# Output stage: ordering between the Vector and Pool engines around the double-buffered layernorm statistics

A Trainium2 kernel in raw Bass, reviewed for correctness before it was run.

## The reference

~~~python
import numpy as np
import jax
import jax.numpy as jnp
def _softmax(x, axis=-1):
    return jax.nn.softmax(x, axis=axis)
def _gelu(x):
    return jax.nn.gelu(x, approximate=True)
def _silu(x):
    return jax.nn.silu(x)
def _sigmoid(x):
    return jax.nn.sigmoid(x)
def _layernorm(x, axis=-1, eps=1e-05):
    m = jnp.mean(x, axis=axis, keepdims=True)
    v = jnp.var(x, axis=axis, keepdims=True)
    return (x - m) / jnp.sqrt(v + eps)
def _scatter_add(tgt, idx, src, axis=0):
    return tgt.at[idx].add(src)
def _segment_sum(src, seg, n):
    return jax.ops.segment_sum(src, seg, n)
kernel_name = 'mk_gnn_ffn_d1_gnn_r32_2986a3'
def setup_inputs(seed: int=0):
    np.random.seed(seed)
    _w = jnp.asarray
    def _rec_inputs():
        import jax
        import jax.numpy as jnp
        _gk = jax.random.key(seed)
        x = -0.0001126 + 1 * jax.random.normal(jax.random.fold_in(_gk, 1), (10000, 768), jnp.float32)
        src = jax.random.randint(jax.random.fold_in(_gk, 2), (10000,), 0, 10000, jnp.int32)
        dst = jax.random.randint(jax.random.fold_in(_gk, 3), (10000,), 0, 10000, jnp.int32)
        _o = jnp.argsort(dst, stable=True)
        src = src[_o]
        dst = dst[_o]
        return (x, src, dst)
    x, src, dst = _rec_inputs()
    def _L0_gnn_setup():
        import jax, jax.numpy as jnp
        import numpy as np
        N_NODES = 10000
        N_EDGES = 2500
        IN_DIM, HID, OUT_DIM, HEADS = (768, 512, 768, 4)
        NEG_SLOPE = 0.2
        def _gat_layer(x, src, dst, W, a_src, a_dst, b, heads, d_out, concat):
            N = x.shape[0]
            h = (x @ W).reshape(N, heads, d_out)
            as_n = jnp.einsum('nhd,hd->nh', h, a_src)
            ad_n = jnp.einsum('nhd,hd->nh', h, a_dst)
            e = jax.nn.leaky_relu(as_n[src] + ad_n[dst], NEG_SLOPE)
            e_max = jax.lax.stop_gradient(jax.ops.segment_max(e, dst, num_segments=N))
            ex = jnp.exp(e - e_max[dst])
            denom = jax.ops.segment_sum(ex, dst, num_segments=N)
            alpha = ex / (denom[dst] + 1e-16)
            msg = alpha[:, :, None] * h[src]
            out = jax.ops.segment_sum(msg, dst, num_segments=N)
            out = out.reshape(N, heads * d_out) if concat else out.mean(axis=1)
            return out + b
        key = jax.random.key(seed)
        ks = jax.random.split(key, 10)
        g = 0.05
        return {'x': jax.random.normal(ks[0], (N_NODES, IN_DIM), jnp.float32), 'edge_index': jax.random.randint(ks[1], (2, N_EDGES), 0, N_NODES, jnp.int64), 'W1': jax.random.normal(ks[2], (IN_DIM, HEADS * HID), jnp.float32) * g, 'a1_src': jax.random.normal(ks[3], (HEADS, HID), jnp.float32) * g, 'a1_dst': jax.random.normal(ks[4], (HEADS, HID), jnp.float32) * g, 'b1': jnp.zeros((HEADS * HID,), jnp.float32), 'W2': jax.random.normal(ks[5], (HEADS * HID, OUT_DIM), jnp.float32) * g, 'a2_src': jax.random.normal(ks[6], (1, OUT_DIM), jnp.float32) * g, 'a2_dst': jax.random.normal(ks[7], (1, OUT_DIM), jnp.float32) * g, 'b2': jnp.zeros((OUT_DIM,), jnp.float32)}
    _L0_gnn_all = _L0_gnn_setup()
    _L0_gnn_in = {k: v for k, v in _L0_gnn_all.items() if k in ('W1', 'a1_src', 'a1_dst', 'b1', 'W2', 'a2_src', 'a2_dst', 'b2')}
    del _L0_gnn_all
    def _L0_ffn_setup():
        import math
        import jax, jax.numpy as jnp
        import numpy as np
        EMBED_CHOICES = [384, 576, 768]
        RATIO_CHOICES = [2, 3, 4]
        E_MAX = 768
        H_MAX = 96
        def new_gelu(x):
            c = math.sqrt(2.0 / math.pi)
            return 0.5 * x * (1.0 + jnp.tanh(c * (x + 0.044715 * x * x * x)))
        def _mixed_coeffs(alpha_e, alpha_r):
            h_idx = jnp.arange(H_MAX)
            d_idx = jnp.arange(E_MAX)
            C0 = jnp.zeros((H_MAX, E_MAX), jnp.float32)
            c0b = jnp.zeros((H_MAX,), jnp.float32)
            C1 = jnp.zeros((E_MAX, H_MAX), jnp.float32)
            c1b = jnp.zeros((E_MAX,), jnp.float32)
            for i, e in enumerate(EMBED_CHOICES):
                m_in = (d_idx < e).astype(jnp.float32)
                for j, r in enumerate(RATIO_CHOICES):
                    a = alpha_e[i] * alpha_r[j]
                    m_out = (h_idx < r * e).astype(jnp.float32)
                    C0 = C0 + a * (m_out[:, None] * m_in[None, :])
                    c0b = c0b + a * m_out
                    C1 = C1 + a * (m_in[:, None] * m_out[None, :])
                    c1b = c1b + a * m_in
            return (C0, c0b, C1, c1b)
        key = jax.random.key(seed)
        ks = jax.random.split(key, 6)
        x = jax.random.normal(ks[0], (8, 64, E_MAX), jnp.float32)
        w_fc = jax.random.normal(ks[1], (H_MAX, E_MAX), jnp.float32) * 0.02
        b_fc = jnp.zeros((H_MAX,), jnp.float32)
        w_proj = jax.random.normal(ks[2], (E_MAX, H_MAX), jnp.float32) * 0.02
        b_proj = jnp.zeros((E_MAX,), jnp.float32)
        alpha_e = jax.nn.softmax(jax.random.normal(ks[3], (3,), jnp.float32))
        alpha_r = jax.nn.softmax(jax.random.normal(ks[4], (3,), jnp.float32))
        return {'x': x, 'w_fc': w_fc, 'b_fc': b_fc, 'w_proj': w_proj, 'b_proj': b_proj, 'alpha_e': alpha_e, 'alpha_r': alpha_r}
    _L0_ffn_all = _L0_ffn_setup()
    _L0_ffn_in = {k: v for k, v in _L0_ffn_all.items() if k in ('w_fc', 'b_fc', 'w_proj', 'b_proj', 'alpha_e', 'alpha_r')}
    del _L0_ffn_all
    return {'x': x, 'src': src, 'dst': dst, 'L0_gnn_W1': _L0_gnn_in['W1'], 'L0_gnn_a1_src': _L0_gnn_in['a1_src'], 'L0_gnn_a1_dst': _L0_gnn_in['a1_dst'], 'L0_gnn_b1': _L0_gnn_in['b1'], 'L0_gnn_W2': _L0_gnn_in['W2'], 'L0_gnn_a2_src': _L0_gnn_in['a2_src'], 'L0_gnn_a2_dst': _L0_gnn_in['a2_dst'], 'L0_gnn_b2': _L0_gnn_in['b2'], 'L0_ffn_w_fc': _L0_ffn_in['w_fc'], 'L0_ffn_b_fc': _L0_ffn_in['b_fc'], 'L0_ffn_w_proj': _L0_ffn_in['w_proj'], 'L0_ffn_b_proj': _L0_ffn_in['b_proj'], 'L0_ffn_alpha_e': _L0_ffn_in['alpha_e'], 'L0_ffn_alpha_r': _L0_ffn_in['alpha_r']}
def reference(x, src, dst, L0_gnn_W1, L0_gnn_a1_src, L0_gnn_a1_dst, L0_gnn_b1, L0_gnn_W2, L0_gnn_a2_src, L0_gnn_a2_dst, L0_gnn_b2, L0_ffn_w_fc, L0_ffn_b_fc, L0_ffn_w_proj, L0_ffn_b_proj, L0_ffn_alpha_e, L0_ffn_alpha_r):
    import jax
    import jax.numpy as jnp
    def _L0_gnn_ref(x, edge_index, W1, a1_src, a1_dst, b1, W2, a2_src, a2_dst, b2):
        import jax, jax.numpy as jnp
        import numpy as np
        N_NODES = 10000
        N_EDGES = 2500
        IN_DIM, HID, OUT_DIM, HEADS = (768, 512, 768, 4)
        NEG_SLOPE = 0.2
        def _gat_layer(x, src, dst, W, a_src, a_dst, b, heads, d_out, concat):
            N = x.shape[0]
            h = (x @ W).reshape(N, heads, d_out)
            as_n = jnp.einsum('nhd,hd->nh', h, a_src)
            ad_n = jnp.einsum('nhd,hd->nh', h, a_dst)
            e = jax.nn.leaky_relu(as_n[src] + ad_n[dst], NEG_SLOPE)
            e_max = jax.lax.stop_gradient(jax.ops.segment_max(e, dst, num_segments=N))
            ex = jnp.exp(e - e_max[dst])
            denom = jax.ops.segment_sum(ex, dst, num_segments=N)
            alpha = ex / (denom[dst] + 1e-16)
            msg = alpha[:, :, None] * h[src]
            out = jax.ops.segment_sum(msg, dst, num_segments=N)
            out = out.reshape(N, heads * d_out) if concat else out.mean(axis=1)
            return out + b
        N = x.shape[0]
        loops = jnp.arange(N, dtype=edge_index.dtype)
        src = jnp.concatenate([edge_index[0], loops])
        dst = jnp.concatenate([edge_index[1], loops])
        h = _gat_layer(x, src, dst, W1, a1_src, a1_dst, b1, HEADS, HID, True)
        h = jax.nn.elu(h)
        out = _gat_layer(h, src, dst, W2, a2_src, a2_dst, b2, 1, OUT_DIM, False)
        return out
    def _L0_ffn_ref(x, w_fc, b_fc, w_proj, b_proj, alpha_e, alpha_r):
        import math
        import jax, jax.numpy as jnp
        import numpy as np
        EMBED_CHOICES = [384, 576, 768]
        RATIO_CHOICES = [2, 3, 4]
        E_MAX = 768
        H_MAX = 96
        def new_gelu(x):
            c = math.sqrt(2.0 / math.pi)
            return 0.5 * x * (1.0 + jnp.tanh(c * (x + 0.044715 * x * x * x)))
        def _mixed_coeffs(alpha_e, alpha_r):
            h_idx = jnp.arange(H_MAX)
            d_idx = jnp.arange(E_MAX)
            C0 = jnp.zeros((H_MAX, E_MAX), jnp.float32)
            c0b = jnp.zeros((H_MAX,), jnp.float32)
            C1 = jnp.zeros((E_MAX, H_MAX), jnp.float32)
            c1b = jnp.zeros((E_MAX,), jnp.float32)
            for i, e in enumerate(EMBED_CHOICES):
                m_in = (d_idx < e).astype(jnp.float32)
                for j, r in enumerate(RATIO_CHOICES):
                    a = alpha_e[i] * alpha_r[j]
                    m_out = (h_idx < r * e).astype(jnp.float32)
                    C0 = C0 + a * (m_out[:, None] * m_in[None, :])
                    c0b = c0b + a * m_out
                    C1 = C1 + a * (m_in[:, None] * m_out[None, :])
                    c1b = c1b + a * m_in
            return (C0, c0b, C1, c1b)
        C0, c0b, C1, c1b = _mixed_coeffs(alpha_e, alpha_r)
        W0 = w_fc * C0
        b0 = b_fc * c0b
        h = jnp.einsum('bte,he->bth', x, W0) + b0
        h = new_gelu(h)
        W1 = w_proj * C1
        b1 = b_proj * c1b
        out = jnp.einsum('bth,eh->bte', h, W1) + b1
        return out
    edge_index = jnp.stack([src, dst])
    x = x + _L0_gnn_ref(_layernorm(x, axis=-1), edge_index, L0_gnn_W1, L0_gnn_a1_src, L0_gnn_a1_dst, L0_gnn_b1, L0_gnn_W2, L0_gnn_a2_src, L0_gnn_a2_dst, L0_gnn_b2)
    x = x + _L0_ffn_ref(_layernorm(x, axis=-1)[None], L0_ffn_w_fc, L0_ffn_b_fc, L0_ffn_w_proj, L0_ffn_b_proj, L0_ffn_alpha_e, L0_ffn_alpha_r)[0]
    return x
_drawn_inputs = setup_inputs
def setup_inputs(seed=0):
    import zlib
    import numpy as np
    out = dict(_drawn_inputs(seed))
    spreads = {'L0_gnn_b1': (0.0, 0.1),
     'L0_gnn_b2': (0.0, 0.1),
     'L0_ffn_b_fc': (0.0, 0.1),
     'L0_ffn_b_proj': (0.0, 0.1)}
    factors = {}
    for name, (base, spread) in spreads.items():
        noise = np.random.default_rng([zlib.crc32(name.encode()), seed]).standard_normal(out[name].shape)
        drawn = base * np.exp(spread * noise) if base else spread * noise
        out[name] = jnp.asarray(drawn.astype(out[name].dtype))
    for name, factor in factors.items():
        out[name] = (out[name] * factor).astype(out[name].dtype)
    return out
~~~

## The kernel before

This version failed with a data race:

~~~text
RaceCondition: Single-core race (core 0)
WRITE(out_nm) without proper synchronization with prior op READ(out_nm) which is Pool instruction #607, but this WRITE is only synchronized with Pool instructions through #597.
Prior Instruction I-12937 :  PL TensorTensor wait:S[out_newton]>=6 out=[dt.float32@out_shift_set:[[2, 100], [1, 1]]] in=[dt.float32@out_nm_set:[[2, 100], [1, 1]], dt.float32@out_rstd_set:[[2, 100], [1, 1]]] op=AluOpType.mult  update:S[out_norm_ready]++1
Current Instruction I-14032 : DVE TensorScalarPtr wait:S[out_chain]>=9 out=[dt.float32@out_nm_set:[[2, 100], [1, 1]]] in=[dt.float32@out_mv_set:[[4, 100], [1, 1]], -1] op0=AluOpType.mult reverse0=False op1=AluOpType.bypass reverse1=False apply_transpose=False is_tensor_scalar_addr=False is_scalar_tensor_tensor=False is_tensor_tensor_scan=False negate_second_output=False 
~~~

Parts that the change does not touch are left out, as marked.

~~~python
from contextlib import ExitStack
import numpy as np
import concourse.bass as bass
from concourse import mybir
ALU = mybir.AluOpType
ACT = mybir.ActivationFunctionType
AX = mybir.AxisListType
F32 = mybir.dt.float32
F16 = mybir.dt.float16
I32 = mybir.dt.int32
N = 10000
E = 10000
D = 768
HEADS, HID = 4, 512
DH = HEADS * HID
F = 96
DC = D // 128
KC = DH // 128
EP, EC = 125, 80
SN = 500
NS = N // SN
TN = 125
NT = SN // TN
WN = 50
NW = N // WN
WPS = SN // WN
WE = 128 - WN
XE = 64
REC = 12
MAX_CHUNKS = E // XE + 1
PAD = 128
OT = 100
OE = 128
NO = N // OT
# ... lines 35 to 40 left out
TABLE = LAYER2.chunks + LAYER2.count + 1
FAR = 1.0e6
LOW = -1.0e30
SX = 2.0 ** 11
SA = 2.0 ** 14
W2C = D + 4
W2 = D + 2
EPS = 1e-5
# ... lines 49 to 59 left out
class Mem:
# ... lines 61 to 66 left out
    def sb(self, name, shape, dt=F32):
        return self.ctx.enter_context(self.nc.sbuf_tensor(f"{self.tag}_{name}", shape, dt))
    def ps(self, name, shape, dt=F32):
        return self.ctx.enter_context(self.nc.psum_tensor(f"{self.tag}_{name}", shape, dt))
    def sem(self, name):
        self.sems.append(self.nc.alloc_semaphore(f"{self.tag}_{name}"))
# ... lines 73 to 76 left out
def persistent(nc, ctx, c):
    c.ident = ctx.enter_context(nc.sbuf_tensor("ident", [128, 128], F32))
    c.ones = ctx.enter_context(nc.sbuf_tensor("ones", [128, 128], F32))
    c.table = ctx.enter_context(nc.sbuf_tensor("table", [1, TABLE], I32))
def layer_weights(nc, ctx, c):
    c.b1 = ctx.enter_context(nc.sbuf_tensor("b1c", [128, KC], F32))
    c.b1s = ctx.enter_context(nc.sbuf_tensor("b1s", [128, KC], F32))
    c.scale = ctx.enter_context(nc.sbuf_tensor("scale", [128, 16], F32))
    c.w1h, c.w1l = (ctx.enter_context(nc.sbuf_tensor(n, [128, DC, DH], F16)) for n in ("w1h", "w1l"))
    c.w2h, c.w2l = (ctx.enter_context(nc.sbuf_tensor(n, [128, KC, W2C], F16)) for n in ("w2h", "w2l"))
# ... lines 87 to 99 left out
NB = 4
NJ = NS // NB
POOL_LOWS = (1, 3)
def stage_normalise(nc, c, io, dr):
    with ExitStack() as ctx:
# ... lines 105 to 132 left out
        VECTOR_LOWS = [t for t in range(NT) if t not in POOL_LOWS]
# ... lines 134 to 196 left out
        def _(dve):
            PER = 2 * NT + NT + 4
# ... lines 199 to 325 left out
class Weights:
    PIECES = 4
# ... lines 328 to 464 left out
def stage_softmax(nc, c, io, table, rec, heads, extra=None, tag="sm"):
    H = heads
# ... lines 467 to 616 left out
ROWS_CHUNK, MASKS_CHUNK, WEIGHTS_CHUNK = 4, 5, 12
STEPS = NT * KC
XPER = 19
AT_STEP = {1 + 6 * i: i for i in range(WPS)}
# ... lines 621 to 1108 left out
GT = 10
NG = NO // GT
AHEAD = 2
X_AHEAD = 4
HB = 5
AB = 5
LOOKS = 5
ROWS_AT, LOOKS_AT, WEIGHTS_AT, REST_AT = 3, 4, 7, 9
LOADS = 3
PREP = 7
CUBE = float(np.sqrt(0.044715))
GELU_C = float(np.sqrt(2.0 / np.pi))
EMBEDS = (384, 576, D)
PARTS = (slice(0, EMBEDS[0]), slice(EMBEDS[0], EMBEDS[1]), slice(EMBEDS[1], EMBEDS[2]))
assert F <= 2 * EMBEDS[0]
def stage_output(nc, c, io, dr):
    with ExitStack() as ctx:
# ... lines 1126 to 1149 left out
        g = m.sb("g", [F + 1, 2, OT])
        pa = m.ps("pa", [128, 1024])
        po = m.ps("po", [128, 1024])
        pt = m.ps("pt", [128, 2, 512])
        look = m.ps("look", [OT, GT, 2])
        hid = m.ps("hid", [F, OT])
        sems = ("par_in", "turned_w", "w_ready", "init", "posed", "slots_in", "idx_ready", "mask_ready",
                "looked", "weights_ready", "att_ready", "agg_done", "x2_ready", "ve_ready", "norm_ready", "newton", "xn_ready",
                "turned", "xt_ready", "h_done", "u_ready", "t_ready", "th_ready", "g_ready", "o_done", "o_ready",
                "own_added", "chain", "setup", "gelu", "prep", "bias_in", "held", "paused")
        (par_in, turned_w, w_ready, init, posed, slots_in, idx_ready, mask_ready, looked, weights_ready,
         att_ready, agg_done, x2_ready, ve_ready, norm_ready, newton, xn_ready, turned, xt_ready, h_done, u_ready, t_ready,
         th_ready, g_ready, o_done, o_ready, own_added, chain, setup, gelu, prep, bias_in, held, paused) = (
             m.sem(n) for n in sems)
        gathered = [m.sem(f"gathered{b}") for b in range(GT)]
        x_in = [m.sem(f"x_in{j}") for j in range(GT)]
        x_out = [m.sem(f"x_out{j}") for j in range(GT)]
        own_in = [m.sem(f"own_in{j}") for j in range(HB)]
        block = ctx.enter_context(nc.Block())
        TILES = NO
        FIRST, LAST = -AHEAD, TILES + 3
        def schedule(eng, iteration):
            for t in range(FIRST, GT):
                iteration(t // GT, t % GT)
            with eng.Fori(1, NG - 2) as grp:
                for j in range(GT):
                    iteration(grp, j)
            for t in range((NG - 2) * GT, LAST + 1):
                iteration(t // GT, t % GT)
        def tile_at(grp, j, ahead):
            at = j + ahead
            there, t = grp + at // GT, GT * grp + at
            return t, at % GT, there, (0 <= t < TILES if isinstance(t, int) else True)
        def beyond(t, n):
            return t >= n if isinstance(t, int) else True
        def looks(j):
            at = LOOKS * (j - LOOKS_AT)
            return range(at, at + LOOKS) if 0 <= at < GT else range(0)
        def next_group(grp):
            return 0 <= grp < NG - 1 if isinstance(grp, int) else True
        @block.sync
        def _(sp):
            row = lambda name: io[name].rearrange("(a d) -> a d", a=1)
            sp.dma_start(ae[:], row("alpha_e").broadcast_to([128, 3])).then_inc(par_in, 16)
            sp.dma_start(ar[:], row("alpha_r").broadcast_to([128, 3])).then_inc(par_in, 16)
            sp.dma_start(wfc[:], io["w_fc"]).then_inc(par_in, 16)
            sp.dma_start(wpr[:], io["w_proj"].rearrange("(k p) f -> p k f", p=128)).then_inc(par_in, 16)
            sp.dma_start(b0[:], io["b_fc"].rearrange("(p a) -> p a", a=1)).then_inc(par_in, 16)
            sp.dma_start(bp[:], row("b_proj")).then_inc(par_in, 16)
            def load_slots(grp, windows):
                for i in windows:
                    load_records(sp, c, LAYER2, dr.rec2, slots, slots_in, GT * grp + i, i)
            def load_rows(t, at, there):
                if beyond(t, GT):
                    sp.wait_ge(x_out[at], 32 * there)
                for lo, hi in row_parts(OT):
                    sp.dma_start(x[lo:hi, at], dr.x1[bass.ds(OT * t + lo, hi - lo), :]).then_inc(x_in[at], 16)
                if beyond(t, HB):
                    sp.wait_ge(own_added, t + 1 - HB)
                for lo, hi in row_parts(OT):
                    sp.dma_start(own[lo:hi, at % HB], dr.h2[bass.ds(OT * t + lo, hi - lo), :]).then_inc(own_in[at % HB], 16)
            def iteration(grp, j):
                t, at, there, ok = tile_at(grp, j, X_AHEAD)
                if ok:
                    load_rows(t, at, there)
                part = (j - WEIGHTS_AT - 1) % GT
                of = grp + 2 if j > WEIGHTS_AT else grp + 1
                if part < LOADS and (not isinstance(of, int) or 1 <= of < NG):
                    sp.wait_ge(weights_ready, of)
                    load_slots(of, range(GT * part // LOADS, GT * (part + 1) // LOADS))
                t, at, there, ok = tile_at(grp, j, -4)
                if ok:
                    sp.wait_ge(o_ready, t + 1)
                    for lo, hi in row_parts(OT):
                        sp.dma_start(dr.out[bass.ds(OT * t + lo, hi - lo), :], x[lo:hi, at]).then_inc(x_out[at], 16)
            sp.wait_ge(init, 2)
            load_slots(0, range(GT // 2))
            for at in range(X_AHEAD - AHEAD):
                load_rows(at, at, 0)
            sp.wait_ge(w_ready, 2)
            sp.dma_start(w1[F:F + 1, :], bp[:]).then_inc(bias_in, 16)
            schedule(sp, iteration)
            for j in range(GT):
                sp.wait_ge(x_out[j], 32 * NG)
        @block.gpsimd
        def _(pool):
            def hold(sem, value):
                pool.wait_ge(sem, value)
                pool.sem_inc(held, 1)
            nc.gpsimd.iota(posi[:], pattern=[[1, OT]], base=0, channel_multiplier=0).then_inc(posed, 1)
            nc.gpsimd.memset(power[:], -0.5).then_inc(posed, 1)
            nc.gpsimd.memset(onehalf[:], 1.5).then_inc(posed, 1)
            nc.gpsimd.memset(rows[:], 0.0).then_inc(posed, 1)
            pool.wait_ge(posed, 4)
            def iteration(grp, j):
                t, at, there, ok = tile_at(grp, j, AHEAD)
                if ok:
                    if at % (GT // 2) == 0:
                        hold(idx_ready, 2 * there + 1 + at // (GT // 2))
                    if beyond(t, GT):
                        hold(agg_done, t + 1 - GT)
                    nc.gpsimd.indirect_dma_start(
                        rows[:, at, :], None, dr.h2[:, :], bass.IndirectOffsetOnAxis(ap=idx_now[:, at:at + 1], axis=0),
                        bounds_check=N - 1, oob_is_err=False).then_inc(gathered[at], 16)
                t, at, there, ok = tile_at(grp, j, 0)
                if ok:
                    rough_, sq_, ve_, rstd_ = (a[:, at % 2:at % 2 + 1] for a in (rough, sq, ve, rstd))
                    nw = Chain(pool, newton, 6 * t)
                    pool.wait_ge(ve_ready, t + 1)
                    nw.link(nc.gpsimd.tensor_tensor(rough_, ve_, power[:], ALU.pow))
                    nw.link(nc.gpsimd.tensor_tensor(sq_, rough_, rough_, ALU.mult))
                    nw.link(nc.gpsimd.tensor_tensor(sq_, sq_, ve_, ALU.mult))
                    nw.link(nc.gpsimd.tensor_tensor(sq_, sq_, power[:], ALU.mult))
                    nw.link(nc.gpsimd.tensor_tensor(sq_, sq_, onehalf[:], ALU.add))
                    if beyond(t, 2):
                        pool.wait_ge(xn_ready, t - 1)
                    nw.link(nc.gpsimd.tensor_tensor(rstd_, rough_, sq_, ALU.mult))
                    nc.gpsimd.tensor_tensor(shift[:, at % 2:at % 2 + 1], nm[:, at % 2:at % 2 + 1], rstd_, ALU.mult)\
                        .then_inc(norm_ready, 1)
            schedule(pool, iteration)
        @block.vector
        def _(dve):
            ch = Chain(dve, setup)
            ch.put(nc.vector.memset(slots[:], 0.0))
            for i in range(GT):
                ch.put(nc.vector.memset(woff[:, i:i + 1], float(-OT * i)))
            ch.put(nc.vector.memset(w1[:], 0.0))
            ch.link(nc.vector.memset(g[:], 1.0))
            nc.vector.memset(mask[:], 0.0).then_inc(init, 1)
            nc.vector.memset(far[:], 0.0).then_inc(init, 1)
            dve.wait_ge(posed, 1)
            ch.link(nc.vector.tensor_copy(pos[:], posi[:]))
            dve.wait_ge(par_in, 16 * 6)
            ch.link(nc.vector.tensor_scalar(pairs[:], ae[:], ar[:, 0:1], None, ALU.mult))
            for n in (1, 2):
                ch.link(nc.vector.scalar_tensor_tensor(out=pairs[:], in0=ae[:], scalar=ar[:, n:n + 1], in1=pairs[:],
                                                       op0=ALU.mult, op1=ALU.add))
            ch.link(nc.vector.tensor_copy(coef[:, 2:3], pairs[:, 2:3]))
            for n in (1, 0):
                ch.link(nc.vector.tensor_tensor(coef[:, n:n + 1], pairs[:, n:n + 1], coef[:, n + 1:n + 2], ALU.add))
            for n, part in enumerate(PARTS):
                ch.put(nc.vector.tensor_scalar(wfc[:, part], wfc[:, part], coef[0:F, n:n + 1], None, ALU.mult))
                ch.put(nc.vector.tensor_scalar(bp[:, part], bp[:, part], coef[0:1, n:n + 1], None, ALU.mult))
            ch.link(nc.vector.tensor_scalar(b0[:], b0[:], coef[0:F, 0:1], None, ALU.mult))
            ch.link(nc.vector.tensor_scalar(b0s[:], b0[:], CUBE, None, ALU.mult))
            nc.vector.memset(th[:], 0.0).then_inc(w_ready, 1)
            nc.vector.memset(u2[:], 0.0).then_inc(w_ready, 1)
            dve.wait_ge(turned_w, 1)
            ch.put(nc.vector.tensor_copy(w0[:].rearrange("p (a k) f -> p a k f", a=2),
                                         pt[:, :, 0:3 * 128].rearrange("p a (k f) -> p a k f", k=3)[:, :, :, 0:F]))
            ch.link(nc.vector.tensor_copy(w1[0:F, :], po[0:F, 0:D]))
            for n, part in enumerate(PARTS):
                ch.put(nc.vector.tensor_scalar(w1[0:F, part], w1[0:F, part], coef[0:F, n:n + 1], 0.5, ALU.mult, ALU.mult))
            ch.wait()
            nc.vector.memset(stats[:], 0.0).then_inc(w_ready, 1)
            def slot_math(grp):
                qc = Chain(dve, prep, PREP * grp)
                dve.wait_ge(slots_in, 16 * GT * (grp + 1))
                qc.link(nc.vector.tensor_tensor(rel[:], slots[:, :, 9], woff[:], ALU.add))
                qc.put(nc.vector.tensor_scalar(woff[:], woff[:], float(-OT * GT), None, ALU.add))
                qc.link(nc.vector.tensor_scalar(far[:], rel[:], float(OT), FAR, ALU.is_ge, ALU.mult))
                qc.link(nc.vector.tensor_tensor(idx[:], slots[:, :, 10], far[:], ALU.add))
            def window_mask(grp, i):
                nc.vector.tensor_scalar(mask[:, i], pos[:], rel[:, i:i + 1], None, ALU.is_equal).then_inc(mask_ready, 1)
            def weights(grp):
                qc = Chain(dve, prep, PREP * grp + 4)
                dve.wait_ge(looked, GT * (grp + 1))
                qc.put(nc.vector.tensor_copy(w_now[:], slots[:, :, 0]))
                qc.put(nc.vector.tensor_copy(rel_now[:], rel[:]))
                qc.link(nc.vector.tensor_scalar(has[:], look[:, :, 1], -1.0, 1.0, ALU.mult, ALU.add))
                nc.vector.tensor_tensor(w_own[:], has[:], look[:, :, 0], ALU.add).then_inc(weights_ready, 1)
                rows_now(grp, 0)
                dve.wait_ge(weights_ready, grp + 1)
            def rows_now(grp, half):
                at = range(GT // 2 * half, GT // 2 * half + GT // 2)
                if not isinstance(grp, int) or grp:
                    for b in at:
                        dve.wait_ge(gathered[b], 16 * grp)
                at = slice(at.start, at.stop)
                nc.vector.tensor_copy(idx_now[:, at], idx[:, at]).then_inc(idx_ready, 1)
            def spread(t, at):
                if beyond(t, AB):
                    dve.wait_ge(agg_done, t + 1 - AB)
                nc.vector.tensor_scalar(att[:, at % AB], pos[:], rel_now[:, at:at + 1], w_now[:, at:at + 1],
                                        ALU.is_equal, ALU.mult).then_inc(att_ready, 1)
            def iteration(grp, j):
                t, at, _, ok = tile_at(grp, j, 0)
                b = at % 2
                col = slice(b, b + 1)
                lc = Chain(dve, chain, 3 * t)
                if ok:
                    dve.wait_ge(agg_done, t + 1)
                    dve.wait_ge(own_added, t + 1)
                    nc.vector.tensor_tensor(x[:, at], x[:, at], pa[0:OT, 0:D], ALU.add).then_inc(x2_ready, 1)
                    dve.wait_ge(x2_ready, t + 1)
                    for half in range(2):
                        lc.put(nc.vector.bn_stats(stats[:, b, half], x[:, at, half * (D // 2):(half + 1) * (D // 2)]))
                    lc.wait()
                    nc.vector.memset(spare[:], 0.0)
                    lc.link(nc.vector.bn_aggr(mv[:, b], stats[:, b].rearrange("p a b -> p (a b)")))
                    nc.vector.tensor_scalar(nm[:, col], mv[:, b, 0:1], -1.0, None, ALU.mult)
                    nc.vector.tensor_scalar(ve[:, col], mv[:, b, 1:2], EPS, None, ALU.add).then_inc(ve_ready, 1)
                    assert lc.n == 3, lc.n
                if next_group(grp):
                    if j == ROWS_AT:
                        slot_math(grp + 1)
                    for i in looks(j):
                        window_mask(grp + 1, i)
                t2, at2, there2, ok2 = tile_at(grp, j, AHEAD)
                if ok2:
                    spread(t2, at2)
                    dve.wait_ge(x_in[at2], 32 * (there2 + 1))
                    dve.wait_ge(own_in[at2 % HB], 32 * (2 * there2 + at2 // HB + 1))
                    nc.vector.scalar_tensor_tensor(out=x[:, at2], in0=own[:, at2 % HB], scalar=w_own[:, at2:at2 + 1],
                                                   in1=x[:, at2], op0=ALU.mult, op1=ALU.add).then_inc(own_added, 1)
                if next_group(grp) and j == WEIGHTS_AT:
                    weights(grp + 1)
                if next_group(grp) and j == REST_AT:
                    rows_now(grp + 1, 1)
                tg, ag, _, okg = tile_at(grp, j, -3)
                gb = ag % 2
                if okg:
                    dve.wait_ge(u_ready, 2 * (tg + 1))
                    nc.vector.scalar_tensor_tensor(out=u2[:, gb], in0=u2[:, gb], scalar=1.0, in1=u[:, gb], op0=ALU.add,
                                                   op1=ALU.mult).then_inc(t_ready, 1)
                tf, af, _, okf = tile_at(grp, j, -4)
                if okf:
                    dve.wait_ge(o_done, tf + 1)
                    nc.vector.tensor_tensor(x[:, af], x[:, af], po[0:OT, 0:D], ALU.add).then_inc(o_ready, 1)
                if okg:
                    dve.wait_ge(th_ready, tg + 1)
                    nc.vector.scalar_tensor_tensor(out=g[0:F, gb], in0=th[:, gb], scalar=1.0, in1=u[:, gb], op0=ALU.add,
                                                   op1=ALU.mult).then_inc(g_ready, 1)
            slot_math(0)
            for i in range(GT):
                window_mask(0, i)
            weights(0)
            rows_now(0, 1)
            schedule(dve, iteration)
        @block.scalar
        def _(act):
            act.wait_ge(init, 2)
            for i in range(GT // 2, GT):
                load_records(act, c, LAYER2, dr.rec2, slots, slots_in, i, i)
            act.wait_ge(w_ready, 2)
            def iteration(grp, j):
                tg, ag, _, okg = tile_at(grp, j, -3)
                if okg:
                    act.wait_ge(t_ready, tg + 1)
                    nc.scalar.activation(th[:, ag % 2], u2[:, ag % 2], ACT.Tanh, scale=GELU_C).then_inc(th_ready, 1)
                t, at, _, ok = tile_at(grp, j, -1)
                if ok:
                    act.wait_ge(turned, t + 1)
                    if beyond(t, 2):
                        act.wait_ge(h_done, t - 1)
                    nc.scalar.activation(xt[:, at % 2].rearrange("p (a k) n -> p a k n", a=2),
                                         pt[:, :, 0:3 * 128].rearrange("p a (k n) -> p a k n", k=3)[:, :, :, 0:OT], ACT.Copy)\
                        .then_inc(xt_ready, 1)
                th_, ah_, _, okh = tile_at(grp, j, -2)
                if okh:
                    act.wait_ge(h_done, th_ + 1)
                    if beyond(th_, 2):
                        act.wait_ge(g_ready, th_ - 1)
                    hb = ah_ % 2
                    nc.scalar.activation(u[:, hb], hid[:], ACT.Identity, bias=b0[:]).then_inc(u_ready, 1)
                    nc.scalar.activation(u2[:, hb], hid[:], ACT.Square, bias=b0s[:], scale=CUBE).then_inc(u_ready, 1)
                t, at, _, ok = tile_at(grp, j, 0)
                if ok:
                    act.wait_ge(norm_ready, t + 1)
                    if beyond(t, 2):
                        act.wait_ge(turned, t - 1)
                    b = at % 2
                    nc.scalar.activation(xn[:, b], x[:, at], ACT.Identity, bias=shift[:, b:b + 1], scale=rstd[:, b:b + 1])\
                        .then_inc(xn_ready, 1)
            schedule(act, iteration)
        @block.tensor
        def _(pe):
            pe.wait_ge(w_ready, 2)
            for k in range(DC):
                pe.transpose(pt[:, k // 3, 128 * (k % 3):128 * (k % 3) + F], wfc[:, 128 * k:128 * k + 128], c.ident[0:F, 0:F])
            for k in range(DC):
                ins = pe.transpose(po[0:F, 128 * k:128 * k + 128], wpr[:, k], c.ident[:])
            ins.then_inc(turned_w, 1)
            def look_up(grp, i):
                pe.wait_ge(mask_ready, GT * grp + i + 1)
                pe.matmul(look[:, i], mask[:, i], slots[:, i, 4:9:4], start=True, stop=True).then_inc(looked, 1)
            for i in range(GT):
                look_up(0, i)
            pe.wait_ge(w_ready, 3)
            pe.wait_ge(bias_in, 16)
            def iteration(grp, j):
                t, at, there, ok = tile_at(grp, j, 1)
                if ok:
                    pe.wait_ge(att_ready, t + 1)
                    if beyond(t, 1):
                        pe.wait_ge(x2_ready, t)
                    pe.wait_ge(gathered[at], 16 * (there + 1))
                    pe.matmul(pa[0:OT, 0:512], att[:, at % AB], rows[:, at, 0:512], start=True, stop=True)
                    pe.matmul(pa[0:OT, 512:D], att[:, at % AB], rows[:, at, 512:D], start=True, stop=True)\
                        .then_inc(agg_done, 1)
                t, at, _, ok = tile_at(grp, j, -1)
                if ok:
                    pe.wait_ge(xn_ready, t + 1)
                    if beyond(t, 1):
                        pe.wait_ge(xt_ready, t)
                    for k in range(DC):
                        ins = pe.transpose(pt[:, k // 3, 128 * (k % 3):128 * (k % 3) + OT], xn[:, at % 2, 128 * k:128 * k + 128],
                                           c.ident[0:OT, 0:OT])
                    ins.then_inc(turned, 1)
                t, at, _, ok = tile_at(grp, j, -2)
                if ok:
                    pe.wait_ge(xt_ready, t + 1)
                    if beyond(t, 1):
                        pe.wait_ge(u_ready, 2 * t)
                    for k in range(DC):
                        ins = pe.matmul(hid[:], w0[:, k], xt[:, at % 2, k], start=(k == 0), stop=(k == DC - 1))
                    ins.then_inc(h_done, 1)
                t, at, _, ok = tile_at(grp, j, -3)
                if ok:
                    pe.wait_ge(g_ready, t + 1)
                    if beyond(t, 1):
                        pe.wait_ge(o_ready, t)
                    pe.matmul(po[0:OT, 0:512], g[:, at % 2], w1[:, 0:512], start=True, stop=True)
                    pe.matmul(po[0:OT, 512:D], g[:, at % 2], w1[:, 512:D], start=True, stop=True).then_inc(o_done, 1)
                if next_group(grp):
                    if j == LOOKS_AT:
                        pe.wait_ge(weights_ready, grp + 1)
                    for i in looks(j):
                        look_up(grp + 1, i)
            schedule(pe, iteration)
class Names:
    pass
def build(nc, ins, out):
    io = {name.removeprefix("L0_gnn_").removeprefix("L0_ffn_"): ap for name, ap in ins.items()}
    dr, c = Names(), Names()
    dr.out = out
    dr.parts = nc.dram_tensor("parts", [N, 2 * D], F16).ap()
    dr.logit1, dr.logit2 = nc.dram_tensor("logit1", [N, 2 * HEADS], F32).ap(), nc.dram_tensor("logit2", [N, 2], F32).ap()
    dr.rec1, dr.rec2 = (nc.dram_tensor(f"rec{n}", [E + PAD, REC], F32).ap() for n in (1, 2))
    dr.h2, dr.x1 = nc.dram_tensor("h2", [N, D], F32).ap(), nc.dram_tensor("x1", [N, D], F32).ap()
    with ExitStack() as ctx:
        persistent(nc, ctx, c)
        stage_constants(nc, c)
        stage_normalise(nc, c, io, dr)
        with ExitStack() as big:
            layer_weights(nc, big, c)
            stage_softmax(nc, c, io, dr.logit1, dr.rec1, HEADS, extra=Weights, tag="sm1")
            stage_layers(nc, c, io, dr)
        stage_softmax(nc, c, io, dr.logit2, dr.rec2, 1, tag="sm2")
        stage_extra_rows(nc, c, io, dr)
        stage_output(nc, c, io, dr)
def kernel(**inputs):
    import concourse.bacc as bacc
    from concourse.bass_utils import run_bass_kernel_spmd
    nc = bacc.Bacc("TRN2", target_bir_lowering=False, num_devices=1)
    arrays, ins = {}, {}
    for name, value in inputs.items():
        a = np.ascontiguousarray(value)
        arrays[f"in_{name}_dram"] = a
        ins[name] = nc.dram_tensor(f"in_{name}_dram", a.shape, mybir.dt.from_np(a.dtype), kind="ExternalInput").ap()
    out = nc.dram_tensor("out_0_dram", [N, D], F32, kind="ExternalOutput").ap()
    build(nc, ins, out)
    r = run_bass_kernel_spmd(nc, [arrays], core_ids=[0])
    return r.results[0]["out_0_dram"]
~~~

## The change

In the output stage the Vector engine writes the negated mean `nm` and the variance plus epsilon `ve` into two alternating columns, and Pool turns them into `rstd` and `shift`. The change makes the Vector engine wait, from the third tile on, until Pool has finished the tile that last used the same column. It uses `norm_ready`, which Pool already raises once per tile on the instruction that reads `nm`. The wait sits after the statistics are aggregated, so that work can still overlap with Pool.

~~~diff
--- before.py
+++ after.py
@@ -1346,8 +1346,10 @@
                         lc.put(nc.vector.bn_stats(stats[:, b, half], x[:, at, half * (D // 2):(half + 1) * (D // 2)]))
                     lc.wait()
                     nc.vector.memset(spare[:], 0.0)
                     lc.link(nc.vector.bn_aggr(mv[:, b], stats[:, b].rearrange("p a b -> p (a b)")))
+                    if beyond(t, 2):
+                        dve.wait_ge(norm_ready, t - 1)
                     nc.vector.tensor_scalar(nm[:, col], mv[:, b, 0:1], -1.0, None, ALU.mult)
                     nc.vector.tensor_scalar(ve[:, col], mv[:, b, 1:2], EPS, None, ALU.add).then_inc(ve_ready, 1)
                     assert lc.n == 3, lc.n
                 if next_group(grp):
~~~

## The check

The check is the build for the chip, then a run in the instruction-level simulator with its race detector on. The run must end, and the outputs must be finite and agree with the reference within bounds. The ways it can end:

A. it passes
B. a data race: two accesses to the same memory (SBUF, PSUM or DRAM) that nothing orders, a PSUM bank conflict among them
C. a semaphore race: a wait that different increments can meet, or an increment or clear that is not ordered with a wait and can change what the wait sees
D. deadlock or hang: instructions wait on each other for ever, whether the build finds the cycle, the simulator stops, or the run times out
E. NaN or inf turns up in an output or on the way
F. wrong values: finite, but they differ from the reference by more than the check allows
G. a read of memory that was never written or still holds another tile's data, or an access out of bounds
H. the build refuses the kernel: no space, an operand or instruction that the hardware rules do not allow, or a check of the builder such as low-precision accumulation
I. the chip stops the program with an error

## The review, before the run

**The reported race.** `nm` and `ve` have two columns, chosen by `b = at % 2`. GT is 10, so the parity stays right across groups and tile t reuses the column of tile t-2. Pool's last read of `nm` is the `shift` product, which carries `.then_inc(norm_ready, 1)`.

The new line is `dve.wait_ge(norm_ready, t - 1)`.
- At t=2 it waits for 1, which is the `shift` of tile 0, the exact read in the report.
- At t=3 it waits for 2, which is tile 1.
- Only Pool raises `norm_ready`, once per tile and in order, so no other increment can satisfy the wait.

**`ve`.** It is written after the same wait. Pool's reads of `ve` are in the `newton` chain, and `shift` follows that chain's sixth link, so they are covered.

**Why only early tiles raced.** From t=4 the previous Vector iteration has waited on `th_ready`. That places ACT past `act.wait_ge(norm_ready, t + 1)` for tile t-2. Tiles 2 and 3 have no such path because `okg` is still false. The new wait covers every t ≥ 2.

**Deadlock.** Vector iteration t now needs Pool iteration t-2 to finish. That iteration needs:
- `ve_ready` ≥ t-1, from Vector iteration t-2;
- the gather of tile t, whose `idx_ready` comes from `rows_now` at Vector iteration t-3 (half 0) or t-6 (half 1);
- `agg_done` ≥ t-9;
- `xn_ready` ≥ t-3, from ACT iteration t-4, which needs Vector and PE work of iteration t-4 or earlier.

Nothing points forward, so there is no cycle.

**Wait value in the loop.** `beyond` is true for a symbolic t, and `t - 1` has the form Pool and ACT already use. `lc.n == 3` is unaffected, since the wait is not part of the chain. `nm` still follows the chain wait that orders `bn_aggr`.

**Later trips, which the failing run never reached:**
- `rstd`, `shift`: Pool waits `xn_ready` ≥ t-1. Safe.
- `mv`: `agg_done` for tile t passes through `att_ready`, raised by the spread after the `nm`/`ve` reads of t-2. Safe.
- `stats`: the chain waits out `bn_aggr`. Safe.
- `xn`, `xt`, `u`/`u2`: `turned`, `h_done`, `g_ready` at t-1. Safe.
- `th`: `t_ready` of a tile follows the previous tile's `g`. Safe.
- `g`: `o_done` of tile tg-1 is waited before the write. Safe.
- `pa`, `pt`, `hid`, `po`: PE waits `x2_ready`, `xt_ready`, two `u_ready` per tile, `o_ready`. Safe.
- `look`: PE waits `weights_ready` before the next group. Safe.
- `rows`, `att`: `agg_done` ≥ t-9 and t-4. Safe.
- `x`: `x_out[at]` ≥ 32·group before reload. Safe.
- `own`: `own_added` ≥ t-4. Safe.
- `idx_now`: every `gathered[b]` is waited before the overwrite. Safe.
- `slots`: reloads wait `weights_ready`, after all reads. `slots_in` expects 160 per group and gets ten DMAs of 16.

**Numerics.** One Newton step from `pow(-0.5)` gives rstd, and `shift` is -mean·rstd. `CUBE` squared is 0.044715. The 0.5 is folded into `w1[0:F]`, and the bias row stays unscaled against the ones row of `g`. These match the reference.

**Least trust.** In `weights`, `w_now` and `rel_now` are overwritten right after `spread` reads them, with no Vector self-wait between. This is write-after-read on one in-order engine, so the later copy should not overtake the read. It first occurs at tile 7, beyond where the earlier run stopped. Second is the bank placement of the small `look` and `hid` tensors. The five PSUM tensors need exactly eight banks if each is padded to whole banks, but the allocator is not shown.

Chances: A 83, B 8, C 1, D 2, E 1, F 3, G 1, H 1, I 0.

Forecast: A

## The result

The version failed with a data race.

~~~text
RaceCondition: Single-core race (core 0)
WRITE(out_w_now) without proper synchronization with prior op READ(out_w_now) which is DVE instruction #3926, but this WRITE is only synchronized with DVE instructions through #3923.
Prior Instruction I-14165 : DVE TensorScalarPtr wait:S[out_agg_done]>=5 out=[dt.float32@out_att_set+400:[[500, 128], [1, 100]]] in=[dt.float32@out_pos_set:[[100, 128], [1, 100]], dt.float32@out_rel_now_set+9:[[10, 128], [1, 1]], dt.float32@out_w_now_set+9:[[10, 128], [1, 1]]] op0=AluOpType.is_equal reverse0=False op1=AluOpType.mult reverse1=False apply_transpose=False is_tensor_scalar_addr=False is_scalar_tensor_tensor=False is_tensor_tensor_scan=False negate_second_output=False  update:S[out_att_ready]++1
Current Instruction I-14170 : DVE TensorCopy wait:S[out_looked]>=20 out=[dt.float32@out_w_now_set:[[10, 128], [1, 10]]] in=[dt.float32@out_slots_set:[[120, 128], [12, 10]]]  update:S[out_prep]++1
~~~

## The repair

A later version passed the same check. Against the failing version:

~~~diff
--- before.py
+++ after.py
@@ -1308,18 +1308,21 @@
                 qc.link(nc.vector.tensor_tensor(rel[:], slots[:, :, 9], woff[:], ALU.add))
                 qc.put(nc.vector.tensor_scalar(woff[:], woff[:], float(-OT * GT), None, ALU.add))
                 qc.link(nc.vector.tensor_scalar(far[:], rel[:], float(OT), FAR, ALU.is_ge, ALU.mult))
                 qc.link(nc.vector.tensor_tensor(idx[:], slots[:, :, 10], far[:], ALU.add))
             def window_mask(grp, i):
                 nc.vector.tensor_scalar(mask[:, i], pos[:], rel[:, i:i + 1], None, ALU.is_equal).then_inc(mask_ready, 1)
             def weights(grp):
                 qc = Chain(dve, prep, PREP * grp + 4)
                 dve.wait_ge(looked, GT * (grp + 1))
+                if not isinstance(grp, int) or grp:
+                    dve.wait_ge(att_ready, GT * grp)
+                    dve.wait_ge(own_added, GT * grp)
                 qc.put(nc.vector.tensor_copy(w_now[:], slots[:, :, 0]))
                 qc.put(nc.vector.tensor_copy(rel_now[:], rel[:]))
                 qc.link(nc.vector.tensor_scalar(has[:], look[:, :, 1], -1.0, 1.0, ALU.mult, ALU.add))
                 nc.vector.tensor_tensor(w_own[:], has[:], look[:, :, 0], ALU.add).then_inc(weights_ready, 1)
                 rows_now(grp, 0)
                 dve.wait_ge(weights_ready, grp + 1)
             def rows_now(grp, half):
                 at = range(GT // 2 * half, GT // 2 * half + GT // 2)
                 if not isinstance(grp, int) or grp:
~~~

## Why

The fault lies in `weights`, which the diff does not touch. It overwrites `w_now` with nothing that waits for the last read of that buffer.

**Which trip.** The tool's numbers fix it.
- The prior instruction waits `agg_done` >= 5. In `spread` that value is `t + 1 - AB`, so with AB = 5 the tile is 9.
- Its input offsets `+9` and output offset `+400` agree: column 9, and slot 9 % 5 = 4 of 100 columns each.
- `spread` runs AHEAD = 2 tiles early, so this is Vector iteration t = 7 of group 0.
- j == WEIGHTS_AT = 7 holds there, so the same iteration calls `weights(grp + 1)`, which is `weights(1)`. Its wait is `looked` >= GT * 2 = 20, as printed.

**The order in that iteration.** Vector issues:
- the `bn_aggr` link;
- the `nm` and `ve` writes;
- `spread(t2, at2)`, which reads `w_now[:, 9]` and `rel_now[:, 9]`;
- the `scalar_tensor_tensor` that raises `own_added`;
- `qc.put(nc.vector.tensor_copy(w_now[:], slots[:, :, 0]))`.

After the `bn_aggr` link, Vector takes no wait that covers tile 9's `spread`.
- `looked` comes from PE, whose look-ups waited on `mask_ready`. Those masks were issued at j = 4 and 5.
- The new `norm_ready` wait at t = 7 asks for 6, which reaches no further than Vector's `ve` write of tile 5.
- `qc.put` raises `prep` without waiting, and the printed copy shows only the `looked` wait.

If the read is #3926, counting back over `ve` (#3925) and `nm` (#3924) gives `bn_aggr` as #3923. That is exactly the "through #3923" of the message. The count fits if separate waits carry no number.

**Relation to the change.** The added wait did its work, since the run passed tile 2, where the `nm` race was reported. The earlier run stopped at tile 2, so it never reached this place. The fault was uncovered, not introduced.

**The repair.** `dve.wait_ge(att_ready, GT * grp)` removes it. With grp = 1 it asks for 10. `att_ready` rises once per tile, on the very instruction that reads `w_now`, so the tenth increment is tile 9's. In the loop, tile 10·grp + 9 gives increment 10·(grp + 1), which matches `weights(grp + 1)`. The wait stands before both copies, so it also covers `rel_now`, which had the same gap but was not reported. This is a real ordering of the read before the write, not a suppressed report. It cannot deadlock, because Vector waits only for its own earlier work.

`dve.wait_ge(own_added, GT * grp)` orders tile 9's read of `w_own` before the later write of `w_own`. That write already follows the `has` link, whose `prep` wait is on an instruction issued after the read. By the "through" accounting it therefore looks redundant. The same accounting suggests that `own_added` alone would also cover the `w_now` read, since its instruction follows `spread`. Neither wait was run without the other. The guard on `grp` only skips group 0, where the count would be 0.

## On a chip

Harm on a chip looks unlikely but is not settled. The VectorE skill page calls the queue's drain no fence for data and measures stale reads only for read-after-write; it measures no write-after-read, and here a whole `scalar_tensor_tensor` lies between the read and the overwrite on the in-order queue. What is shown is that the checker objects.

## The review in hindsight

The review named the exact place and then forecast A. The step that went wrong is: "This is write-after-read on one in-order engine, so the later copy should not overtake the read." It assumed that the race detector accepts queue order for a same-engine overwrite, and did not check that.

The review had applied the stricter rule itself a few lines earlier. For `mv`, also a same-engine overwrite, it looked for a semaphore path: "`agg_done` for tile t passes through `att_ready`". Asking the same of `w_now` would have found no path: `looked` reaches no further than Vector iteration 5, and `qc.put` does not wait.

The code gives a hint too. In `slot_math`, the update of `woff` comes after a `link` on the instruction that reads `woff`, so that overwrite is ordered by a wait.

The analysis of the added `norm_ready` wait was right, and the run bore it out by passing tile 2. So was the remark that the doubtful spot first occurs at tile 7, beyond where the earlier run stopped.

## What to carry to other kernels

In this run the race detector did not accept queue order alone between a read and a later overwrite on the Vector engine; look for a semaphore wait that covers the last read. For a buffer refilled once per group, find the last reader on each engine before the refill, take the semaphore that reader raises, and check that the refill waits for that count or for one that covers it, such as the increment of a compute instruction issued after the read on the same engine. When a fix moves a run past its first race, trace the code beyond the old stopping point as if it were new, with one standard for every buffer.
